# A change to a kernel

A Trainium2 kernel in raw Bass. Each change is traced through the code before it is run; then its result is given, and at the end why.

## The inputs

From the reference program:

~~~python
kernel_name = 'mk_hybrid_d1_jaxref_r4_1fb269'
~~~

The reference program's inputs, by name, type and shape:

~~~text
L0_attn_a_x: float32 [2, 2048, 256]
L0_attn_a_WQ: float32 [256, 256]
L0_attn_a_bQ: float32 [256]
L0_attn_a_WK: float32 [256, 256]
L0_attn_a_bK: float32 [256]
L0_attn_a_WV: float32 [256, 256]
L0_attn_a_bV: float32 [256]
L0_attn_a_WO: float32 [256, 256]
L0_attn_a_bO: float32 [256]
L0_attn_a_WQr: float32 [16, 16]
L0_attn_a_WKr: float32 [16, 16]
L0_attn_b_A_log: float32 [256, 16]
L0_attn_b_D_param: float32 [256]
L0_attn_b_W_bc: float32 [256, 32]
L0_attn_b_W_dt: float32 [256, 64]
L0_attn_b_W_dtproj: float32 [64, 256]
L0_attn_b_b_dtproj: float32 [256]
L0_ffn_router_w: float32 [64, 256]
L0_ffn_w_gate: float32 [64, 256, 192]
L0_ffn_w_up: float32 [64, 256, 192]
L0_ffn_w_down: float32 [64, 192, 256]
L0_ffn_ws_gate_up: float32 [256, 384]
L0_ffn_ws_down: float32 [192, 256]
~~~

## The kernel

This version passes the check below. Parts that the changes do not touch are left out, as marked.

~~~python
from contextlib import ExitStack
import numpy as np
import concourse.bass as bass
from concourse import mybir
F32 = mybir.dt.float32
BF16 = mybir.dt.bfloat16
I32 = mybir.dt.int32
U32 = mybir.dt.uint32
ALU = mybir.AluOpType
ACT = mybir.ActivationFunctionType
AX = mybir.AxisListType
P = 128
BATCH, SEQ, D = 2, 2048, 256
TOK = BATCH * SEQ
TILES = TOK // P
DC = D // P
HEADS, DK = 16, 16
GT = 4
GROUP = GT * P
GROUPS = TOK // GROUP
KT = SEQ // P
QC = SEQ // GROUP
LN_EPS = 1e-5
BANK = 512
EXPERTS, TOP, CAP, FF = 64, 8, 128, 192
FC, FP = 2, 96
ROW = D + EXPERTS
# ... lines 28 to 39 left out
    def sb(self, name, shape, dt=F32):
        return self.ctx.enter_context(self.nc.sbuf_tensor(f"{self.tag}_{name}", shape, dt))
    def ps(self, name, shape, dt=F32):
        return self.ctx.enter_context(self.nc.psum_tensor(f"{self.tag}_{name}", shape, dt))
    def sem(self, name):
        self.sems.append(self.nc.alloc_semaphore(f"{self.tag}_{name}"))
        return self.sems[-1]
# ... lines 47 to 51 left out
    def __init__(self, eng, sem, start=0):
        self.eng, self.sem, self.start, self.n = eng, sem, start, 0
# ... lines 54 to 59 left out
    def __init__(self, eng, turn, a=1, b=0, held=None):
        self.eng, self.turn, self.a, self.b = eng, turn, a, b
# ... lines 62 to 73 left out
def v(x):
    return x.value() if isinstance(x, Step) else x
def early(n, k):
    return isinstance(n, int) and n < k
def turns(eng, body, count, ring, first, last):
    assert (last - first) % ring == 0 and first >= 1
    for n in range(first):
        body(n, n % ring, n // ring, count - 1 - n)
    with eng.Fori(0, (last - first) // ring) as i:
        at = Step(eng, i)
        for n in range(first, first + ring):
            body(at * ring + n, n % ring, at + n // ring, count - last)
    for n in range(last, count):
        body(n, n % ring, n // ring, count - 1 - n)
# ... lines 88 to 111 left out
def phase_qkv(nc, io, x_sb, v_sb, ident, q_dram, k_dram, sums, table):
    with ExitStack() as ctx:
# ... lines 114 to 134 left out
        w_in = m.sem("w_in")
        x_in = m.sem("x_in")
        consts = m.sem("consts")
        cleared = m.sem("cleared")
        blocks = m.sem("blocks")
# ... lines 140 to 147 left out
        turned = m.sem("turned")
# ... lines 149 to 162 left out
        FIRST, LAST = 2, GROUPS - 2
# ... lines 164 to 238 left out
        def _(dve):
# ... lines 240 to 252 left out
            def norm(n):
                own = Chain(dve, dve_own, n * OWN_LN)
                rows = [tile_of(x_sb, v(n * GT) + j) for j in range(GT)]
# ... lines 256 to 341 left out
def phase_attention(nc, v_sb, a_sb, q_dram, k_dram):
    SLOTS = 3
    NH = BATCH * HEADS
    STEPS = QC * KT
    HALF = 8
    GR = STEPS // HALF
    LEAD = KT
    LOADS = 2 * len(Q_PARTS)
    FIRST, LAST = 1, NH - 4
    assert (LAST - FIRST) % SLOTS == 0 and STEPS % SLOTS == 1
    with ExitStack() as ctx:
# ... lines 353 to 369 left out
        O = pO[:, 0:KT * (DK + 1)].rearrange("p (t c d) -> p t c d", c=QC, d=DK + 1)
# ... lines 371 to 373 left out
        consts = m.sem("consts")
# ... lines 375 to 380 left out
        summed = m.sem("summed")
# ... lines 382 to 391 left out
        def heads(eng, head, first=FIRST, last=LAST):
            for n in range(first):
                head(n, n % SLOTS, n // SLOTS, NH - 1 - n)
            with eng.Fori(0, (last - first) // SLOTS) as i:
                at = Step(eng, i)
# ... lines 397 to 451 left out
        def _(act):
# ... lines 453 to 457 left out
            def head(n, s, turn, ahead):
                for g in range(GR):
                    if not (start(n) and g < 2):
                        act.wait_ge(summed, v(GR * n + g - 1))
# ... lines 462 to 471 left out
        def _(dve):
# ... lines 473 to 478 left out
            def negate(n, s):
# ... lines 480 to 483 left out
                dve.tensor_scalar(nm[:, 0, :], mx[:, :], -1.0, None, ALU.mult).then_inc(nm_hi, 1)
                dve.wait_ge(nm_hi, v(n + 1))
                dve.scalar_tensor_tensor(out=nm[:, 1, :], in0=mx[:, :], scalar=-1.0, in1=nm[:, 0, :],
                                         op0=ALU.mult, op1=ALU.subtract).then_inc(nm_ready, 1)
# ... lines 488 to 492 left out
            def normalise(n):
# ... lines 494 to 498 left out
                dve.tensor_tensor(dst.rearrange("p n (c t) d -> p (n c) t d", c=QC),
                                  O[:, :, :, 0:DK].rearrange("p t c d -> p c t d"),
                                  rden[:, :, :].rearrange("p c (t a) -> p c t a", a=1).to_broadcast([P, QC, GT, DK]),
                                  ALU.mult).then_inc(normed, 1)
# ... lines 503 to 525 left out
        def _(pe):
# ... lines 527 to 544 left out
            def values(n, s, g, half):
                if half == 0:
                    pe.wait_ge(expd, v(STEPS * n + HALF * (g + 1)))
# ... lines 548 to 551 left out
                for j in range(QC * half, QC * half + QC):
                    t, c = (HALF * g + j) // QC, j % QC
                    mm = pe.matmul(pA[32 * c:32 * c + DK + 1, :], vh[s][:, t, :],
                                   probs[:, (HALF * g + j) % (2 * HALF), :],
                                   start=(t == 0), stop=(t == KT - 1), skip_group_check=True)
                if half:
                    mm.then_inc(summed, 1)
            def combine(n, last=False):
# ... lines 560 to 564 left out
                for t in range(GT):
                    mm = pe.matmul(O[:, t, :, :].rearrange("p c d -> p (c d)"), acc_sb[:, t * P:(t + 1) * P],
                                   comb[:, :, :].rearrange("p c d -> p (c d)"), start=True, stop=True)
                mm.then_inc(combined, 1)
# ... lines 569 to 603 left out
def phase_attention_out(nc, io, x_sb, a_sb, ident):
    with ExitStack() as ctx:
# ... lines 606 to 608 left out
        rows = m.sb("rows", [P, 2, GT, D])
# ... lines 610 to 612 left out
        w_in = m.sem("w_in")
        staged = m.sem("staged")
        turned = m.sem("turned")
# ... lines 616 to 621 left out
        def _(sp):
            sp.dma_start(wo[:, :, :], io["WO"].rearrange("(c p) n -> p c n", p=P)).then_inc(w_in, 16)
            sp.dma_start(bo[:, :], row_bcast(io["bO"], D)).then_inc(w_in, 16)
        @block.gpsimd
        def _(pool):
            pool.wait_ge(w_in, 32)
            with pool.Fori(0, GROUPS) as g:
                rows_g = x_sb[:, bass.ds(g * GT, GT), :]
                pool.tensor_tensor(rows_g, rows_g,
                                   bo[:, :].rearrange("p (a n) -> p a n", a=1).to_broadcast([P, GT, D]),
                                   ALU.add).then_inc(biased, 1)
        @block.scalar
        def _(act):
            def stage(n, s):
                if not early(n, 2):
                    act.wait_ge(turned, v(n - 1))
                src = a_sb[:, bass.ds(v(n) // QC, 1), :, bass.ds((v(n) % QC) * GT, GT), :]
                act.activation(rows[:, s, :, :].rearrange("p t (h d) -> p h t d", d=DK),
                               src.rearrange("p b h t d -> p (b h) t d"), ACT.Copy).then_inc(staged, 1)
            def group(n, s, turn, ahead):
                act.wait_ge(turned, v(n + 1))
                if not early(n, 2):
                    act.wait_ge(made, v(n * 2 - 2))
                act.activation(aT[:, s, :, :], pT[:, :, :], ACT.Copy).then_inc(aT_ready, 1)
# ... lines 646 to 662 left out
        def _(pe):
            pe.wait_ge(w_in, 32)
            def turn_group(n, s):
# ... lines 666 to 668 left out
                for c in range(DC):
                    for t in range(GT):
                        mm = pe.transpose(pT[:, c, t * P:(t + 1) * P], rows[:, s, t, c * P:(c + 1) * P], ident[:, :])
                mm.then_inc(turned, 1)
            def group(n, s, turn, ahead):
# ... lines 674 to 676 left out
                for j in range(2):
                    if not early(n, 1):
                        pe.wait_ge(added, v(n * 2 + (j - 1)))
                    for t in range(2):
                        for c in range(DC):
                            at = (2 * j + t) * P
                            mm = pe.matmul(pO[:, j, t * D:(t + 1) * D], aT[:, s, c, at:at + P], wo[:, c, :],
                                           start=(c == 0), stop=(c == DC - 1))
                    mm.then_inc(made, 1)
            turn_group(0, 0)
            turns(pe, group, GROUPS, 2, 2, GROUPS - 2)
def phase_route(nc, io, tag, x_sb, ident, table, order, xnT_all):
    G = 4
    N = TILES // G
    HT = TILES // 2
    with ExitStack() as ctx:
        m = Mem(nc, ctx, tag)
        rw = m.sb("rw", [EXPERTS, D])
        rwT = m.sb("rwT", [P, DC, EXPERTS])
        ranki = m.sb("ranki", [P, TILES], I32)
# ... lines 697 to 701 left out
        rows = m.sb("rows", [P, 2, G, ROW])
        xnT = m.sb("xnT", [P, DC, GROUP])
        lg = m.sb("lg", [P, G, EXPERTS])
        less = m.sb("less", [P, G, EXPERTS])
        mx = m.sb("mx", [P, G])
        left = m.sb("left", [P, G, EXPERTS])
        top = m.sb("top", [P, G, TOP])
        mask = m.sb("mask", [P, G, EXPERTS])
        ex = m.sb("ex", [P, G, EXPERTS])
        exm = m.sb("exm", [P, G, EXPERTS])
        den = m.sb("den", [P, G])
        rden = m.sb("rden", [P, G])
        val = m.sb("val", [P, 2, 2, EXPERTS])
# ... lines 715 to 717 left out
        VT = pV[:, 0:2 * P]
        w_in = m.sem("w_in")
        consts = m.sem("consts")
# ... lines 721 to 727 left out
        turned = m.sem("turned")
# ... lines 729 to 740 left out
        FIRST, LAST = 2, N - 2
        @block.sync
        def _(sp):
            sp.dma_start(rw[:, :], io["router_w"]).then_inc(w_in, 16)
            dst = table[0:TOK, :].rearrange("(h t p) c -> p h t c", p=P, h=2)
            def group(n, s, turn, ahead):
                sp.wait_ge(weights, v(n + 1))
                for h in range(2):
                    sp.dma_start(dst[:, h, bass.ds(v(n * 2), 2), :], rows[:, s, 2 * h:2 * h + 2, :])\
                      .then_inc(stored[s], 16)
            turns(sp, group, N, 2, FIRST, LAST)
# ... lines 752 to 754 left out
        def _(pool):
# ... lines 756 to 760 left out
            turns(pool, group, N, 2, FIRST, LAST)
        @block.scalar
        def _(act):
            def copy_xnT(n):
                act.wait_ge(turned, v(n + 1))
                if not early(n, 1):
                    act.wait_ge(logits, v(n))
                act.activation(xnT[:, :, :], pT[:, :, :], ACT.Copy).then_inc(xnT_ready, 1)
                act.activation(xnT_all[:, :, bass.ds(v(n * GROUP), GROUP)], pT[:, :, :], ACT.Copy).then_inc(kept, 1)
# ... lines 770 to 777 left out
            turns(act, group, N, 2, FIRST, LAST)
            act.wait_ge(kept, N)
        @block.vector
        def _(dve):
# ... lines 782 to 784 left out
            dve.tensor_copy(rwT[:, :, :], pT[:, :, 0:EXPERTS]).then_inc(rwT_ready, 1)
# ... lines 786 to 790 left out
            def norm(n, s, turn):
# ... lines 792 to 794 left out
                for q in range(G):
                    dve.tensor_scalar(rows[:, s, q, 0:D], tile_of(x_sb, v(n * 2) + HT * (q // 2) + q % 2),
                                      mom[:, 4, q:q + 1], rstd[:, q:q + 1],
                                      ALU.subtract, ALU.mult).then_inc(xn_ready, 1)
# ... lines 799 to 801 left out
            def group(n, s, turn, ahead):
# ... lines 803 to 810 left out
                dve.tensor_copy(lg[:, :, :].rearrange("p g e -> p (g e)"), pL[:, s, 0:G * EXPERTS]).then_inc(lg_out, 1)
# ... lines 812 to 818 left out
                dve.tensor_tensor(less[:, :, :], lg[:, :, :],
                                  mx[:, :].rearrange("p (g a) -> p g a", a=1).to_broadcast([P, G, EXPERTS]),
# ... lines 821 to 828 left out
                rk = rank[:, :].rearrange("p (h t) -> p h t", h=2)[:, :, bass.ds(v(n * 2), 2)]
                dve.tensor_tensor(val[:, :, :, :].rearrange("p t h e -> p h t e"),
                                  mask[:, :, :].rearrange("p (h t) e -> p h t e", h=2),
                                  rk.rearrange("p h (t a) -> p h t a", a=1).to_broadcast([P, 2, 2, EXPERTS]),
                                  ALU.mult).then_inc(val_ready, 1)
                dve.wait_ge(exp_ready, v(n + 1))
                dve.wait_ge(val_ready, v(n + 1))
                own(dve.tensor_tensor(exm[:, :, :], ex[:, :, :], mask[:, :, :], ALU.mult))
                own.settle()
                own(dve.tensor_reduce(den[:, :], exm[:, :, :], AX.X, ALU.add))
# ... lines 839 to 842 left out
                dve.tensor_tensor(rows[:, s, :, D:ROW], exm[:, :, :],
                                  rden[:, :].rearrange("p (g a) -> p g a", a=1).to_broadcast([P, G, EXPERTS]),
                                  ALU.mult).then_inc(weights, 1)
            def keep_order(n):
                dve.wait_ge(val_turned, v(n + 1))
                dve.tensor_copy(order[:, bass.ds(v(n * 256), 256)], VT).then_inc(val_out, 1)
            moments(0)
            norm(0, 0, 0)
            turns(dve, group, N, 2, FIRST, LAST)
# ... lines 852 to 855 left out
        def _(pe):
            pe.wait_ge(w_in, 16)
            for c in range(DC):
                mm = pe.transpose(pT[:, c, 0:EXPERTS], rw[:, c * P:(c + 1) * P], ident[0:EXPERTS, 0:EXPERTS])
            mm.then_inc(rw_turned, 1)
            pe.wait_ge(rwT_ready, 1)
            def turn_group(n, s):
# ... lines 863 to 865 left out
                for c in range(DC):
                    for q in range(G):
                        mm = pe.transpose(pT[:, c, q * P:(q + 1) * P], rows[:, s, q, c * P:(c + 1) * P], ident[:, :])
                mm.then_inc(turned, 1)
            def logits_of(n, s):
# ... lines 871 to 873 left out
                for q in range(G):
                    for c in range(DC):
                        mm = pe.matmul(pL[:, s, q * EXPERTS:(q + 1) * EXPERTS], xnT[:, c, q * P:(q + 1) * P],
                                       rwT[:, c, :], start=(c == 0), stop=(c == DC - 1))
                mm.then_inc(logits, 1)
            def group(n, s, turn, ahead):
                if ahead:
                    turn_group(n + 1, (s + 1) % 2)
                    logits_of(n + 1, (s + 1) % 2)
                pe.wait_ge(val_ready, v(n + 1))
                if not early(n, 1):
                    pe.wait_ge(val_out, v(n))
                for j in range(2):
                    mm = pe.transpose(VT[:, j * P:(j + 1) * P], val[:, j, :, :].rearrange("p h e -> p (h e)"),
                                      ident[:, :])
                mm.then_inc(val_turned, 1)
            turn_group(0, 0)
            logits_of(0, 0)
# ... lines 892 to 899 stand in the diff
    with ExitStack() as ctx:
        m = Mem(nc, ctx, tag)
        firsts = m.sb("firsts", [P, CAP])
        both = m.sb("both", [EXPERTS, 2 * CAP])
        slots = m.sb("slots", [EXPERTS, CAP])
        sloti = m.sb("sloti", [P, 1], I32)
        slotf = m.sb("slotf", [P, 1])
        found = m.sb("found", [P, EXPERTS])
        empty = m.sb("empty", [P, EXPERTS])
        ids = m.sb("ids", [P, EXPERTS], I32)
        s_wgu = m.sb("s_wgu", [P, DC, 2 * FF])
        s_wd = m.sb("s_wd", [FP, FC, D])
# ... lines 912 to 927 stand in the diff
        pY = m.ps("pY", [P, 2, BANK])
        pI = m.ps("pI", [P, BANK])
        s_bank = [pX[0:FP, 0, :], pX[0:FP, 1, :], pG[0:FP, 0, :], pG[0:FP, 1, :]]
        ids_own = m.sem("ids_own")
        moved = m.sem("moved")
        listed = m.sem("listed")
        ids_turned = m.sem("ids_turned")
        ids_ready = m.sem("ids_ready")
        s_w_in = m.sem("s_w_in")
        s_gated = m.sem("s_gated")
        s_out = m.sem("s_out")
        s_hh_ready = m.sem("s_hh_ready")
# ... lines 940 to 949 stand in the diff
        gated = m.sem("gated")
        silu_ready = m.sem("silu_ready")
        hh_ready = m.sem("hh_ready")
        down = m.sem("down")
# ... lines 954 to 982 stand in the diff
                    rows = x_sb[:, bass.ds(v(n * 2) + HT * h, 2), :]
                    pool.tensor_tensor(rows, rows, s_y[:, h, :].rearrange("p (t d) -> p t d", t=2), ALU.add)\
                        .then_inc(s_added, 1)
            def shared(n, s, turn, ahead):
                for c in range(FC):
                    pool.wait_ge(s_out, v(n * 4 + (c + 3)))
                    if not early(n, 2):
                        pool.wait_ge(s_down, v(n * 2 - 2))
                    pool.tensor_tensor(s_hh[:, s, c, :], s_gu[:, s, c, :], s_gu[:, s, FC + c, :], ALU.mult)\
                        .then_inc(s_hh_ready, 1)
                if not early(n, 1):
                    shared_add(n - 1)
# ... lines 995 to 1027 stand in the diff
        @block.scalar
        def _(act):
            def shared_y(n, h):
                act.wait_ge(s_down, v(n * 2 + (h + 1)))
                if not early(n, 1):
                    act.wait_ge(s_added, v(n * 2 + (h - 1)))
                act.activation(s_y[:, h, :], pY[:, h, :], ACT.Copy).then_inc(s_y_ready, 1)
            def shared(n, s, turn, ahead):
                for f in range(2 * FC):
                    act.wait_ge(s_gated, v(n * 4 + (f + 1)))
                    if not early(n, 2):
                        act.wait_ge(s_hh_ready, v(n * 2 - 2))
                    act.activation(s_gu[:, s, f, :], s_bank[f], ACT.Silu if f < FC else ACT.Copy).then_inc(s_out, 1)
                    if f % 2 and not early(n, 1):
                        shared_y(n - 1, f // 2)
# ... lines 1043 to 1062 stand in the diff
            def largest(out, src):
                for k in range(CAP // TOP):
                    own(dve.max(out[:, k * TOP:(k + 1) * TOP], src))
                    own.settle()
                    if k < CAP // TOP - 1:
                        own(dve.match_replace(src, out[:, k * TOP:(k + 1) * TOP], src, 0.0))
                        own.settle()
            largest(firsts, order[:, :])
            dve.tensor_copy(both[:, 0:CAP], firsts[0:EXPERTS, :]).then_inc(listed, 1)
# ... lines 1072 to 1078 stand in the diff
            own(dve.tensor_scalar(found[:, :], pI[:, 0:EXPERTS], -1.0, float(TOK), ALU.mult, ALU.add))
# ... lines 1080 to 1101 stand in the diff
            def shared_down(n, s, h):
                pe.wait_ge(s_hh_ready, v(n * 2 + 2))
                if not early(n, 1):
                    pe.wait_ge(s_y_ready, v(n * 2 + (h - 1)))
                for q in range(2):
                    for c in range(FC):
                        at = (2 * h + q) * P
                        mm = pe.matmul(pY[:, h, q * D:(q + 1) * D], s_hh[:, s, c, at:at + P], s_wd[:, c, :],
                                       start=(c == 0), stop=(c == FC - 1))
                mm.then_inc(s_down, 1)
            def shared(n, s, turn, ahead):
                for f in range(2 * FC):
                    if not early(n, 1):
                        pe.wait_ge(s_out, v(n * 4 + (f - 3)))
                    for c in range(DC):
                        mm = pe.matmul(s_bank[f], s_wgu[:, c, f * FP:(f + 1) * FP],
                                       xnT_all[:, c, bass.ds(v(n * GROUP), GROUP)],
                                       start=(c == 0), stop=(c == DC - 1))
                    mm.then_inc(s_gated, 1)
                    if f % 2 and not early(n, 1):
                        shared_down(n - 1, (s + 1) % 2, f // 2)
            turns(pe, shared, N, 2, 2, N - 2)
            for h in range(2):
                shared_down(N - 1, (N - 1) % 2, h)
            pe.wait_ge(listed, 2)
# ... lines 1127 to 1168 stand in the diff
        part = m.sb("part", [P, 2, 2, GT, D])
        s_in = [m.sem(f"s_in{s}") for s in range(2)]
        added = m.sem("added")
        stored = m.sem("stored")
        block = ctx.enter_context(nc.Block())
        FIRST, LAST = 2, GROUPS - 2
        def group_of(a, n):
            return a[:, bass.ds(v(n * GT), GT), :]
        @block.sync
        def _(sp):
            def load(n, s):
                if not early(n, 2):
                    sp.wait_ge(added, v((n - 1) * 2))
                for q in range(2):
                    src = sums[q][0:TOK, :].rearrange("(t p) d -> p t d", p=P)
# ... lines 1184 to 1191 left out
            turns(sp, group, GROUPS, 2, FIRST, LAST)
            sp.wait_ge(stored, 16 * GROUPS)
        @block.vector
        def _(dve):
            def group(n, s, turn, ahead):
                dve.wait_ge(s_in[s], v(turn * 32 + 32))
                for q in range(2):
# ... lines 1199 to 1201 left out
                    dve.tensor_tensor(row, row, part[:, s, q, :, :], ALU.add).then_inc(added, 1)
            turns(dve, group, GROUPS, 2, FIRST, LAST)
            dve.wait_ge(added, 2 * GROUPS)
def ffn(nc, io, tag, x_sb, ident, table, sums, out):
    with ExitStack() as ctx:
# ... lines 1207 to 1209 left out
        phase_route(nc, io, tag + "r", x_sb, ident, table, order, xnT_all)
        phase_experts(nc, io, tag + "e", x_sb, ident, order, xnT_all, table, sums)
        if out is not None:
            phase_merge(nc, tag + "m", x_sb, sums, out)
STATES, DT_RANK = 16, 64
BC = 2 * STATES
def phase_ssm_in(nc, io, tag, x_sb, sums, ident, xnT, delta, du, bc3, negA, dcol, sel, bc_dram):
    with ExitStack() as ctx:
# ... lines 1218 to 1245 left out
        w_in = m.sem("w_in")
# ... lines 1247 to 1249 left out
        consts = m.sem("consts")
# ... lines 1251 to 1254 left out
        turned = m.sem("turned")
# ... lines 1256 to 1273 left out
        FIRST, LAST = 2, GROUPS - 2
        def cols(a, n):
            at = bass.ds(v(n * GROUP), GROUP)
            return a[:, :, at] if len(a.shape) == 3 else a[:, at]
        @block.sync
        def _(sp):
            def load(n, s):
                if not early(n, 2):
                    sp.wait_ge(merged, v(n * 2 - 2))
                for q in range(2):
                    src = sums[q][0:TOK, :].rearrange("(t p) d -> p t d", p=P)
                    sp.dma_start(part[:, s, q, :, :], src[:, bass.ds(v(n * GT), GT), :]).then_inc(s_in[s], 16)
            load(0, 0)
            sp.dma_start(wdt[:, :, :], io["W_dt"].rearrange("(c p) r -> p c r", p=P)).then_inc(w_in, 16)
            sp.dma_start(wdp[:, :], io["W_dtproj"]).then_inc(w_in, 16)
            with nc.allow_non_contiguous_dma(reason="short rows of small weights"):
                for r in range(3):
                    sp.dma_start(wbc[:, :, BC * r:BC * r + BC],
                                 io["W_bc"].rearrange("(c p) n -> p c n", p=P)).then_inc(w_in, 16)
                sp.dma_start(bcol[:, :], io["b_dtproj"].rearrange("(c p) -> p c", p=P)).then_inc(w_in, 16)
                sp.dma_start(dcol[:, :], io["D_param"].rearrange("(c p) -> p c", p=P)).then_inc(w_in, 16)
                sp.dma_start(alog[:, :, :], io["A_log"].rearrange("(c p) n -> p c n", p=P)).then_inc(w_in, 16)
            def group(n, s, turn, ahead):
# ... lines 1297 to 1299 left out
                sp.dma_start(bc_dram[:, bass.ds(v(n * GROUP), GROUP)], bc_row[:, s, :]).then_inc(row_stored[s], 16)
            turns(sp, group, GROUPS, 2, FIRST, LAST)
# ... lines 1302 to 1304 left out
        def _(pool):
# ... lines 1306 to 1312 left out
            def merge(n, s, turn):
                pool.wait_ge(s_in[s], v(turn * 32 + 32))
                rows = x_sb[:, bass.ds(v(n * GT), GT), :]
                for q in range(2):
                    if q:
                        pool.wait_ge(merged, v(n * 2 + 1))
                    pool.tensor_tensor(rows, rows, part[:, s, q, :, :], ALU.add).then_inc(merged, 1)
            def product(n):
                pool.wait_ge(delta_ready, v(n + 1))
                pool.wait_ge(xnT_ready, v(n * 2 + 2))
                pool.tensor_tensor(cols(du, n), cols(delta, n), cols(xnT, n), ALU.mult).then_inc(du_ready, 1)
# ... lines 1324 to 1332 left out
            turns(pool, group, GROUPS, 2, FIRST, LAST)
# ... lines 1334 to 1337 left out
        def _(act):
            act.wait_ge(w_in, 16 * 8)
            act.activation(alog[:, :, :], alog[:, :, :], ACT.Exp).then_inc(a_ready, 1)
            def copy_xnT(n):
                act.wait_ge(turned, v(n + 1))
                act.activation(cols(xnT, n), pT[:, :, :], ACT.Copy).then_inc(xnT_ready, 2)
            def group(n, s, turn, ahead):
# ... lines 1345 to 1347 left out
                act.activation(low[:, :], pL[0:DT_RANK, :], ACT.Copy).then_inc(low_ready, 1)
# ... lines 1349 to 1351 left out
                act.activation(bc_hi[:, :], pB[0:3 * BC, :], ACT.Copy).then_inc(hi_ready, 1)
                if not early(n, 2):
                    act.wait_ge(row_stored[s], v(turn * 16))
                act.activation(bc_row[:, s, :], pB[0:BC, :], ACT.Copy).then_inc(row_ready, 1)
                act.wait_ge(hi_ready, v(n + 1))
                act.activation(cols(bc3, n)[0:BC, :], bc_hi[0:BC, :], ACT.Copy).then_inc(hi_placed, 1)
# ... lines 1358 to 1376 left out
        def _(dve):
            dve.wait_ge(a_ready, 1)
            dve.tensor_scalar(negA[:, :, :], alog[:, :, :], -1.0, None, ALU.mult).then_inc(a_ready, 1)
            dve.wait_ge(consts, 1)
            OWN_LN, OWN_BC, OWN_SOFT = 10, 2, 3
            def norm(n):
# ... lines 1383 to 1387 left out
                if not early(n, 1):
                    dve.wait_ge(turned, v(n))
                for j in range(GT):
                    dve.tensor_scalar(xn[:, j, :], tile_of(x_sb, v(n * GT) + j), mom[:, 4, j:j + 1], rstd[:, j:j + 1],
                                      ALU.subtract, ALU.mult).then_inc(xn_ready, 1)
            def group(n, s, turn, ahead):
# ... lines 1394 to 1404 left out
                dve.tensor_copy(cols(bc3, n)[BC:2 * BC, :], bc_mid[BC:2 * BC, :]).then_inc(bc_ready, 1)
# ... lines 1406 to 1423 left out
                dve.tensor_tensor(cols(delta, n), fixed[:, :, :], pos[:, :, :], ALU.add).then_inc(delta_ready, 1)
# ... lines 1425 to 1430 left out
        def _(pe):
            pe.wait_ge(w_in, 16 * 8)
            def turn_group(n):
# ... lines 1434 to 1436 left out
                for c in range(DC):
                    for q in range(GT):
                        mm = pe.transpose(pT[:, c, q * P:(q + 1) * P], xn[:, q, c * P:(c + 1) * P], ident[:, :])
                mm.then_inc(turned, 1)
            def group(n, s, turn, ahead):
# ... lines 1442 to 1444 left out
                for c in range(DC):
                    mm = pe.matmul(pL[0:DT_RANK, :], wdt[:, c, :], cols(xnT, n)[:, c, :],
                                   start=(c == 0), stop=(c == DC - 1))
                mm.then_inc(projected, 1)
                if not early(n, 1):
                    pe.wait_ge(bc_ready, v(n * 2))
                for c in range(DC):
                    mm = pe.matmul(pB[0:3 * BC, :], wbc[:, c, :], cols(xnT, n)[:, c, :],
                                   start=(c == 0), stop=(c == DC - 1))
                mm.then_inc(projected, 1)
# ... lines 1455 to 1457 left out
                for c in range(DC):
                    mm = pe.matmul(pD[:, c, :], wdp[:, c * P:(c + 1) * P], low[:, :], start=True, stop=True)
                mm.then_inc(dt_done, 1)
# ... lines 1461 to 1464 left out
def phase_scan(nc, tag, ident, xnT, delta, du, bc3, negA, dcol, sel, bc_dram):
# ... lines 1466 to 1472 left out
    with ExitStack() as ctx:
# ... lines 1474 to 1482 left out
        pY = m.ps("pY", [P, DC, BANK])
        consts = m.sem("consts")
# ... lines 1485 to 1493 left out
        summed = m.sem("summed")
        y_ready = m.sem("y_ready")
# ... lines 1496 to 1505 left out
        def at(b, k):
# ... lines 1507 to 1530 left out
        def _(pool):
            for i, sem in enumerate(from_one):
                pool.memset(begun[:, i:i + 1], 0.0).then_inc(sem, 1)
            pool.memset(begun[:, 7:8], 0.0).then_inc(consts, 1)
            def inputs(b, k):
# ... lines 1536 to 1545 left out
                pool.tensor_tensor(bh[k % H_RING][:, :, :], du[:, :, col(b, k)],
                                   b_sb[s][:, :].rearrange("p (a n) -> p a n", a=1).to_broadcast([P, DC, SPAN]),
                                   ALU.mult).then_inc(bx_ready, 1)
            def outputs(b, k):
# ... lines 1550 to 1553 left out
                pool.wait_ge(summed, b * STEPS + ((0 if before is None else before + 1) + 1))
                pool.tensor_tensor(hc[hc_slot(k)][:, :, :], bh[k % H_RING][:, :, :],
                                   c_sb[i % C_RING][:, :].rearrange("p (a n) -> p a n", a=1)
                                   .to_broadcast([P, DC, SPAN]), ALU.mult).then_inc(hc_pool, 1)
# ... lines 1558 to 1566 left out
        def _(act):
# ... lines 1568 to 1575 left out
            def keep(b, k):
                act.wait_ge(h_ready, b * (DC * STEPS) + (DC * (k + 1) + 1))
                act.activation(carry[:, :, k % STATES:k % STATES + 1], bh[k % H_RING][:, :, SPAN - 1:SPAN],
                               ACT.Copy).then_inc(kept, 1)
# ... lines 1580 to 1587 left out
        def _(dve):
            dve.wait_ge(consts, 1)
            def scans(b, k):
# ... lines 1591 to 1594 left out
                for c in range(DC):
                    i = DC * k + c
                    dve.wait_ge(decay_ready, b * (DC * STEPS) + (i + 1))
                    dve.tensor_tensor_scan(bh[k % H_RING][:, c, :], pD[:, i % D_RING, :], bh[k % H_RING][:, c, :],
                                           0.0 if k < STATES else carry[:, c, n:n + 1],
                                           ALU.mult, ALU.add).then_inc(h_ready, 1)
# ... lines 1601 to 1624 left out
        def _(pe):
# ... lines 1626 to 1631 left out
            def total(b, k):
# ... lines 1633 to 1639 left out
                for c in range(DC):
                    mm = pe.matmul(pY[:, c, :], ident[:, :], hc[hc_slot(k)][:, c, :],
# ... lines 1642 to 1651 left out
def phase_ssm_out(nc, tag, x_sb, yT, ident):
    with ExitStack() as ctx:
        m = Mem(nc, ctx, tag)
        y = m.sb("y", [P, 2, DC, 2 * P])
        pY = m.ps("pY", [P, 2, BANK])
        staged = m.sem("staged")
        turned = m.sem("turned")
# ... lines 1659 to 1669 left out
        def _(dve):
            def pair(n, s, turn, ahead):
                dve.wait_ge(turned, v(n + 1))
                rows = x_sb[:, bass.ds(v(n * 2), 2), :]
# ... lines 1674 to 1678 left out
        def _(pe):
            def pair(n, s, turn, ahead):
# ... lines 1681 to 1683 left out
                for t in range(2):
                    for c in range(DC):
                        mm = pe.transpose(pY[:, s, t * D + c * P:t * D + (c + 1) * P],
# ... lines 1687 to 1703 left out
def build(nc, io, out):
    q_dram = nc.dram_tensor("query_parts", [3, BATCH * D, SEQ], BF16, kind="Internal").ap()
    k_dram = nc.dram_tensor("key_parts", [3, BATCH * D, SEQ], BF16, kind="Internal").ap()
    table = nc.dram_tensor("token_table", [TOK + P, ROW], F32, kind="Internal").ap()
    sums = [nc.dram_tensor(f"expert_sum{i}", [TOK + P, D], F32, kind="Internal").ap() for i in range(4)]
    nc.disable_value_cache = True
    with ExitStack() as ctx:
        m = Mem(nc, ctx, "all")
        ident = m.sb("ident", [P, P])
# ... lines 1713 to 1728 left out
def kernel(**inputs):
# ... lines 1730 to 1732 left out
    arrays, io = {}, {}
    for prefix, names in NAMES.items():
        for name in names:
            a = np.ascontiguousarray(inputs[prefix + name])
            arrays[f"in_{name}"] = a
            io[name] = nc.dram_tensor(f"in_{name}", a.shape, mybir.dt.from_np(a.dtype), kind="ExternalInput").ap()
# ... lines 1739 to 1742 left out
~~~

## The check

Each version is built for the chip and then run in the instruction-level simulator with its race detector on. The run must end, and the outputs must be finite and agree with the reference within bounds. A version can fail by a data race, a semaphore race, a deadlock, NaN or inf, wrong values, a read of memory that it has not written, or a refusal by the build. The simulator fills memory that was never written with NaN and refuses most reads of bytes that still belong to an earlier tile. The race detector takes semaphore waits and drains, with what follows from them, as order. Queue order serves between TensorE's matmuls and transposes, except in the row-tile case below; on another engine it does not order a compute instruction's write after an earlier compute instruction's read, whatever the distance. It also counts as data races, when nothing orders them, two engines on one PSUM bank and 32-partition quadrant, reads included; two matmuls from different row tiles of one tiling mode into one bank and quadrant; and two Pool instructions in which different Q7 cores both read or both write the same 16 partitions, the cores being counted from each operand's start partition. A wait on an engine's compute instruction covers its earlier compute instructions. Most reads of SBUF or PSUM bytes last written under another tensor's name are refused, padding included.

## Change 1, to the kernel above

~~~diff
--- before.py
+++ after.py
@@ -892,8 +892,9 @@
             turns(pe, group, N, 2, FIRST, LAST)
 def phase_experts(nc, io, tag, x_sb, ident, order, xnT_all, table, sums):
     R = 6
+    WR = 10
     LEAD = 4
-    HALF = 16 * R // 2
+    H, BLOCKS = FF // 3, 3
     G = 4
     N = TILES // G
     HT = TILES // 2
@@ -912,16 +913,12 @@
         s_gu = m.sb("s_gu", [FP, 2, 2 * FC, GROUP])
         s_hh = m.sb("s_hh", [FP, 2, FC, GROUP])
         s_y = m.sb("s_y", [P, 2, 2 * D])
-        wg = m.sb("wg", [P, R, DC, FF])
-        wu = m.sb("wu", [P, R, DC, FF])
-        wd = m.sb("wd", [FP, R, FC, D])
-        idx = [m.sb(f"idx{s}", [P, 1], I32) for s in range(R)]
+        wgu = m.sb("wgu", [P, WR, DC, 2 * FF])
+        wd = m.sb("wd", [P, WR, 2, D])
         xg = [m.sb(f"xg{s}", [P, ROW]) for s in range(R)]
-        zero = m.sb("zero", [P, 1], I32)
-        stood = m.sb("stood", [P, 2], I32)
         xT = m.sb("xT", [P, 2, DC * P])
-        sg = m.sb("sg", [FP, 2, FC * P])
-        hh = m.sb("hh", [FP, 2, FC * P])
+        sg = m.sb("sg", [P, 2, BLOCKS * CAP])
+        hh = m.sb("hh", [P, 2, 2, CAP])
         y = [m.sb(f"y{s}", [P, D]) for s in range(R)]
         pX = m.ps("pX", [P, 2, BANK])
         pG = m.ps("pG", [P, 2, BANK])
@@ -940,10 +937,9 @@
         s_down = m.sem("s_down")
         s_y_ready = m.sem("s_y_ready")
         s_added = m.sem("s_added")
-        w_in = [m.sem(f"w_in{s}") for s in range(R)]
+        w_in = [m.sem(f"w_in{s}") for s in range(WR)]
         consts = m.sem("consts")
-        stands = m.sem("stands")
-        idx_ready = m.sem("idx_ready")
+        padded = m.sem("padded")
         x_in = [m.sem(f"x_in{s}") for s in range(R)]
         turned = m.sem("turned")
         xT_ready = m.sem("xT_ready")
@@ -954,29 +950,28 @@
         y_ready = m.sem("y_ready")
         summed = [m.sem(f"summed{s}") for s in range(2)]
         block = ctx.enter_context(nc.Block())
-        FIRST = R + 1
-        LAST = FIRST + (EXPERTS - FIRST - LEAD) // R * R
         @block.sync
         def _(sp):
             sp.dma_start(s_wgu[:, :, :], io["ws_gate_up"].rearrange("(c p) n -> p c n", p=P)).then_inc(s_w_in, 16)
             sp.dma_start(s_wd[:, :, :], io["ws_down"].rearrange("(c p) n -> p c n", p=FP)).then_inc(s_w_in, 16)
-            def expert(n, s, turn, ahead):
-                if isinstance(n, int) and n == R:
+            sp.wait_ge(padded, 1)
+            for n in range(EXPERTS):
+                w = n % WR
+                if n == WR:
                     sp.wait_ge(listed, 1)
                     sp.dma_start(both[:, CAP:2 * CAP], firsts[EXPERTS:P, :]).then_inc(moved, 16)
-                if not early(n, R):
-                    sp.wait_ge(down, v(n - (R - 1)))
-                for name, tile in (("w_gate", wg), ("w_up", wu)):
-                    sp.dma_start(tile[:, s, :, :], io[name][bass.ds(v(n), 1), :, :]
-                                 .rearrange("e (p c) f -> p (e c) f", c=DC)).then_inc(w_in[s], 16)
-                sp.dma_start(wd[:, s, :, :], io["w_down"][bass.ds(v(n), 1), :, :]
-                             .rearrange("e (p c) f -> p (e c) f", c=FC)).then_inc(w_in[s], 16)
-            turns(sp, expert, EXPERTS, R, FIRST, LAST)
+                if n >= WR:
+                    sp.wait_ge(down, n - WR + 1)
+                for k, name in enumerate(("w_gate", "w_up")):
+                    sp.dma_start(wgu[:, w, :, k * FF:(k + 1) * FF], io[name][n].rearrange("(p c) f -> p c f", c=DC))                      .then_inc(w_in[w], 16)
+                rows = io["w_down"][n].rearrange("(p r) d -> p r d", r=BLOCKS)
+                sp.dma_start(wd[0:H, w, :, :], rows[:, 0:2, :]).then_inc(w_in[w], 16)
+                sp.dma_start(wd[H:P, w, 0, :], rows[:, 2, :]).then_inc(w_in[w], 16)
         @block.gpsimd
         def _(pool):
-            pool.memset(zero[:, :], 0).then_inc(consts, 1)
+            pool.memset(wd[H:P, :, 1, :], 0.0).then_inc(padded, 1)
+            pool.memset(hh[H:P, :, 1, :], 0.0).then_inc(padded, 1)
             pool.iota(sloti[:, :], [[0, 1]], base=0, channel_multiplier=1).then_inc(consts, 1)
-            pool.wait_ge(consts, 2)
             def shared_add(n):
                 for h in range(2):
                     pool.wait_ge(s_y_ready, v(n * 2 + (h + 1)))
@@ -995,33 +990,24 @@
             turns(pool, shared, N, 2, 2, N - 2)
             shared_add(N - 1)
             pool.wait_ge(ids_ready, 1)
-            def stand(k):
-                return pool.tensor_tensor(stood[:, k:k + 1], zero[:, :], zero[:, :], ALU.add)
-            def gather(n, s, turn):
-                pool.tensor_tensor(idx[s][:, :], ids[:, bass.ds(v(n), 1)], zero[:, :], ALU.add).then_inc(idx_ready, 1)
-                pool.wait_ge(idx_ready, v(n + 1))
-                if not early(n, R):
-                    pool.wait_ge(y_ready, v(n - (R - 1)))
-                stand(0)
-                pool.indirect_dma_start(out=xg[s][:, :], out_offset=None, in_=table[:, :],
-                                        in_offset=bass.IndirectOffsetOnAxis(ap=idx[s][:, 0:1], axis=0))\
-                    .then_inc(x_in[s], 16)
-            def expert(n, s, turn, ahead):
-                if not early(n, 2):
-                    pool.wait_ge(summed[s % 2], v(turn * HALF + 16 * (s // 2)))
-                if ahead >= LEAD:
-                    gather(n + LEAD, (s + LEAD) % R, turn + (s + LEAD) // R)
-                pool.wait_ge(y_ready, v(n + 1))
-                if not early(n, 1):
-                    pool.wait_ge(stands, v(n))
-                stand(1).then_inc(stands, 1)
-                pool.indirect_dma_start(out=sums[s % 2][:, :],
-                                        out_offset=bass.IndirectOffsetOnAxis(ap=idx[s][:, 0:1], axis=0),
-                                        in_=y[s][:, :], in_offset=None, compute_op=ALU.add)\
-                    .then_inc(summed[s % 2], 16)
+            def gather(n):
+                if n >= R:
+                    pool.wait_ge(y_ready, n - R + 1)
+                pool.indirect_dma_start(out=xg[n % R][:, :], out_offset=None, in_=table[:, :],
+                                        in_offset=bass.IndirectOffsetOnAxis(ap=ids[:, n:n + 1], axis=0))\
+                    .then_inc(x_in[n % R], 16)
             for n in range(LEAD):
-                gather(n, n, 0)
-            turns(pool, expert, EXPERTS, R, FIRST, LAST)
+                gather(n)
+            for n in range(EXPERTS):
+                if n + LEAD < EXPERTS:
+                    gather(n + LEAD)
+                pool.wait_ge(y_ready, n + 1)
+                if n >= 2:
+                    pool.wait_ge(summed[n % 2], 16 * (n // 2))
+                pool.indirect_dma_start(out=sums[n % 2][:, :],
+                                        out_offset=bass.IndirectOffsetOnAxis(ap=ids[:, n:n + 1], axis=0),
+                                        in_=y[n % R][:, :], in_offset=None, compute_op=ALU.add)\
+                    .then_inc(summed[n % 2], 16)
             pool.wait_ge(s_added, 2 * N)
             for q in range(2):
                 pool.wait_ge(summed[q], 16 * EXPERTS // 2)
@@ -1043,20 +1029,21 @@
             turns(act, shared, N, 2, 2, N - 2)
             for h in range(2):
                 shared_y(N - 1, h)
-            def copy_x(n, q):
-                act.wait_ge(turned, v(n + 1))
-                if not early(n, 2):
-                    act.wait_ge(gated, v(n - 1))
-                act.activation(xT[:, q, :], pX[:, q, 0:DC * P], ACT.Copy).then_inc(xT_ready, 1)
-            def expert(n, s, turn, ahead):
-                if ahead:
-                    copy_x(n + 1, (s + 1) % 2)
-                act.wait_ge(gated, v(n + 1))
-                if not early(n, 2):
-                    act.wait_ge(hh_ready, v(n - 1))
-                act.activation(sg[:, s % 2, :], pG[0:FP, s % 2, 0:FC * P], ACT.Silu).then_inc(silu_ready, 1)
-            copy_x(0, 0)
-            turns(act, expert, EXPERTS, R, FIRST, LAST)
+            def copy_x(n):
+                act.wait_ge(turned, n + 1)
+                if n >= 2:
+                    act.wait_ge(gated, n - 1)
+                act.activation(xT[:, n % 2, :], pX[:, n % 2, 0:DC * P], ACT.Copy).then_inc(xT_ready, 1)
+            copy_x(0)
+            for n in range(EXPERTS):
+                if n + 1 < EXPERTS:
+                    copy_x(n + 1)
+                act.wait_ge(gated, n + 1)
+                if n >= 2:
+                    act.wait_ge(hh_ready, 2 * (n - 1))
+                act.activation(sg[H:P, n % 2, 0:2 * CAP], pG[0:H, n % 2, 0:2 * CAP], ACT.Silu).then_inc(silu_ready, 1)
+                act.activation(sg[H:P, n % 2, 2 * CAP:3 * CAP], pG[0:H, n % 2, 2 * CAP:3 * CAP],
+                               ACT.Silu).then_inc(silu_ready, 1)
         @block.vector
         def _(dve):
             own = Chain(dve, ids_own)
@@ -1072,7 +1059,7 @@
             dve.wait_ge(listed, 1)
             dve.wait_ge(moved, 16)
             largest(slots, both[:, :])
-            dve.wait_ge(consts, 2)
+            dve.wait_ge(consts, 1)
             dve.tensor_copy(slotf[:, :], sloti[:, :]).then_inc(listed, 1)
             dve.wait_ge(ids_turned, 1)
             dve.wait_ge(listed, 2)
@@ -1080,22 +1067,26 @@
             own(dve.tensor_scalar(empty[:, :], pI[:, 0:EXPERTS], 0.0, slotf[:, 0:1], ALU.is_equal, ALU.mult))
             own.settle()
             dve.tensor_tensor(ids[:, :], found[:, :], empty[:, :], ALU.add).then_inc(ids_ready, 1)
-            def weigh(n, s, turn):
-                dve.wait_ge(down, v(n + 1))
-                if not early(n, R):
-                    dve.wait_ge(summed[s % 2], v(turn * HALF + (16 * (s // 2 + 1) - HALF)))
-                dve.tensor_scalar(y[s][:, :], pY[:, s % 2, 0:D], xg[s][:, bass.ds(v(n + D), 1)], None,
+            def weigh(n):
+                dve.wait_ge(down, n + 1)
+                if n >= R:
+                    dve.wait_ge(summed[n % 2], 16 * ((n - R) // 2 + 1))
+                dve.tensor_scalar(y[n % R][:, :], pY[:, n % 2, 0:D], xg[n % R][:, D + n:D + n + 1], None,
                                   ALU.mult).then_inc(y_ready, 1)
-            def expert(n, s, turn, ahead):
-                dve.wait_ge(silu_ready, v(n + 1))
-                if not early(n, 2):
-                    dve.wait_ge(down, v(n - 1))
-                dve.tensor_tensor(hh[:, s % 2, :], sg[:, s % 2, :], pG[0:FP, s % 2, FC * P:2 * FC * P],
+            dve.wait_ge(padded, 2)
+            for n in range(EXPERTS):
+                q = n % 2
+                dve.wait_ge(silu_ready, 2 * n + 1)
+                if n >= 2:
+                    dve.wait_ge(down, n - 1)
+                dve.tensor_tensor(hh[0:H, q, :, :].rearrange("p c n -> p (c n)"), sg[H:P, q, 0:2 * CAP],
+                                  pG[H:P, q, 0:2 * CAP], ALU.mult).then_inc(hh_ready, 1)
+                dve.wait_ge(silu_ready, 2 * n + 2)
+                dve.tensor_tensor(hh[H:P, q, 0, :], sg[H:P, q, 2 * CAP:3 * CAP], pG[H:P, q, 2 * CAP:3 * CAP],
                                   ALU.mult).then_inc(hh_ready, 1)
-                if not early(n, 1):
-                    weigh(n - 1, (s - 1) % R, turn + (s - 1) // R)
-            turns(dve, expert, EXPERTS, R, FIRST, LAST)
-            weigh(EXPERTS - 1, (EXPERTS - 1) % R, (EXPERTS - 1) // R)
+                if n >= 1:
+                    weigh(n - 1)
+            weigh(EXPERTS - 1)
         @block.tensor
         def _(pe):
             pe.wait_ge(s_w_in, 32)
@@ -1127,42 +1118,41 @@
             pe.transpose(pI[:, 0:EXPERTS], slots[:, :], ident[0:EXPERTS, 0:EXPERTS]).then_inc(ids_turned, 1)
             pe.wait_ge(s_out, 4 * N)
             pe.wait_ge(s_y_ready, 2 * N)
-            def turn_x(n, s, turn):
-                pe.wait_ge(x_in[s], v(turn * 16 + 16))
-                if not early(n, 2):
-                    pe.wait_ge(xT_ready, v(n - 1))
-                cols = xg[s][:, 0:D].rearrange("t (p c) -> t c p", c=DC)
+            def turn_x(n):
+                pe.wait_ge(x_in[n % R], 16 * (n // R + 1))
+                if n >= 2:
+                    pe.wait_ge(xT_ready, n - 1)
+                cols = xg[n % R][:, 0:D].rearrange("t (p c) -> t c p", c=DC)
                 for c in range(DC):
-                    mm = pe.transpose(pX[:, s % 2, c * P:(c + 1) * P], cols[:, c, :], ident[:, :])
+                    mm = pe.transpose(pX[:, n % 2, c * P:(c + 1) * P], cols[:, c, :], ident[:, :])
                 mm.then_inc(turned, 1)
-            def down_product(n, s):
-                pe.wait_ge(hh_ready, v(n + 1))
-                if not early(n, 2):
-                    pe.wait_ge(y_ready, v(n - 1))
-                for c in range(FC):
-                    mm = pe.matmul(pY[:, s % 2, 0:D], hh[:, s % 2, c * P:(c + 1) * P], wd[:, s, c, :],
-                                   start=(c == 0), stop=(c == FC - 1))
+            def down_product(n):
+                pe.wait_ge(hh_ready, 2 * (n + 1))
+                if n >= 2:
+                    pe.wait_ge(y_ready, n - 1)
+                for c in range(2):
+                    mm = pe.matmul(pY[:, n % 2, 0:D], hh[:, n % 2, c, :], wd[:, n % WR, c, :],
+                                   start=(c == 0), stop=(c == 1))
                 mm.then_inc(down, 1)
-            def expert(n, s, turn, ahead):
-                if ahead:
-                    turn_x(n + 1, (s + 1) % R, turn + (s + 1) // R)
-                pe.wait_ge(xT_ready, v(n + 1))
-                pe.wait_ge(w_in[s], v(turn * 48 + 48))
-                if not early(n, 2):
-                    pe.wait_ge(hh_ready, v(n - 1))
-                for k, w in enumerate((wg, wu)):
-                    cols = w[:, s, :, :].rearrange("p c (f k) -> p c k f", k=FC)
-                    for f in range(FC):
-                        for c in range(DC):
-                            at = (FC * k + f) * P
-                            mm = pe.matmul(pG[0:FP, s % 2, at:at + P], cols[:, c, f, :],
-                                           xT[:, s % 2, c * P:(c + 1) * P], start=(c == 0), stop=(c == DC - 1))
+            turn_x(0)
+            pe.wait_ge(padded, 2)
+            for n in range(EXPERTS):
+                w, q = n % WR, n % 2
+                if n + 1 < EXPERTS:
+                    turn_x(n + 1)
+                pe.wait_ge(xT_ready, n + 1)
+                pe.wait_ge(w_in[w], 64 * (n // WR + 1))
+                if n >= 2:
+                    pe.wait_ge(hh_ready, 2 * (n - 1))
+                blocks = wgu[:, w, :, :].rearrange("p c (n r) -> p c r n", r=BLOCKS)
+                for k in range(BLOCKS):
+                    for c in range(DC):
+                        mm = pe.matmul(pG[:, q, k * CAP:(k + 1) * CAP], blocks[:, c, k, :], xT[:, q, c * P:(c + 1) * P],
+                                       start=(c == 0), stop=(c == DC - 1))
                 mm.then_inc(gated, 1)
-                if not early(n, 1):
-                    down_product(n - 1, (s - 1) % R)
-            turn_x(0, 0, 0)
-            turns(pe, expert, EXPERTS, R, FIRST, LAST)
-            down_product(EXPERTS - 1, (EXPERTS - 1) % R)
+                if n >= 1:
+                    down_product(n - 1)
+            down_product(EXPERTS - 1)
 def phase_merge(nc, tag, x_sb, sums, out):
     with ExitStack() as ctx:
         m = Mem(nc, ctx, tag)
~~~

### Trace

1. Hunks in order.
- Constants: `WR = 10`, `H, BLOCKS = 64, 3`; `HALF` goes.
- Buffers: `wg`, `wu` become `wgu` [128, 10, 2, 384]; `wd` [128, 10, 2, 256]; `sg` [128, 2, 384]; `hh` [128, 2, 2, 128]; `idx`, `zero`, `stood` go.
- Semaphores: ten `w_in`, new `padded`; `stands`, `idx_ready` go.
- SP: unrolled loop, four DMAs per expert, wait on `padded`.
- Pool: two memsets, gather and scatter indexed from `ids[:, n:n + 1]`, `stand` ops removed.
- ACT: two Silu per expert, `pG[0:H]` to `sg[H:P]`.
- DVE: `consts` wait 1; two products per expert; `weigh` unrolled.
- PE: three 128-wide blocks into `pG[:, q]`; down product over 128 partitions.

2. Layout. Column j of `wgu` is gate for j < 192, up otherwise. `"p c (n r) -> p c r n"` gives block k, partition n column 3n + k. For n < 64 that is gate feature 3n + k (at most 191); for n = 64 + p it is 192 + 3p + k, the up feature 3p + k. So `pG[0:64]` holds gate and `pG[64:128]` up of the same features. `hh[0:H, q, c]` gets features 3p + c for c = 0, 1; `hh[H:P, q, 0]` gets 3p + 2. `wd[0:H, w, c]` takes `rows[:, c]`, row 3p + c; `wd[H:P, w, 0]` row 3p + 2. `hh[H:P, :, 1]` and `wd[H:P, :, 1]` are zeros from the memsets. The contraction sums all 192 features once.

3. PSUM. `pG[:, q]` is one bank; 384 of 512 columns are used. Block k finishes both c before block k + 1 starts, so the later `start=True` clears bits of finished groups only and leaves data.

4. `padded` producers. Pool increments twice: `wd` memset, then `hh` memset. SP waits for 1, which covers the `wd` memset; SP's DMAs write `wd[0:H]` and `wd[H:P, w, 0]`, bytes disjoint from the memset in any case. DVE and PE wait for 2 before the expert loops. Do the two memsets conflict across Q7 cores? Both start at partition 64 and span 64 partitions, so counted from the start partition core k of each touches the same 16 partitions: same cores, different tensors. The following `iota` writes `sloti` from partition 0, so partitions 64–79 are written by core 4 there and by core 0 in the memsets, with no wait between them. The check counts two Pool instructions in which different cores both write the same 16 partitions. Whether it needs the same bytes or counts different tensors is not stated; this stays open.

5. The same pairing with the later Pool instructions. The old code had `pool.wait_ge(consts, 2)` after the iota; it is gone. The first `shared` product writes `s_hh[:, s, c, :]`, partitions 0–95 from partition 0, after only `wait_ge(s_out, 3)`, which follows from PE's `s_w_in` wait and nothing of `padded` (SP's wait on `padded` comes after the shared-weight DMAs). Partitions 64–95 are written by cores 4 and 5 there, and by cores 0 and 1 in the memsets. The check's wording lists this case beside the PSUM bank case, "both read or both write the same 16 partitions", which includes read against read; a read-read pair carries no data hazard, so the rule concerns partitions, not bytes. On that reading the `hh` memset against the `iota` is a counted race: memset core 0 and iota core 4 both write partitions 64–79, unordered. The Trainium skill, "GPSIMD Engine Reference", states that consecutive Pool instructions are no barrier between cores.

6. ACT two Silus reading PSUM against DVE. Expert 0: ACT issues Silu A (`pG[0:64, 0, 0:256]`, `silu_ready` 1) and Silu B (`pG[0:64, 0, 256:384]`, `silu_ready` 2). DVE waits `silu_ready` ≥ 1 and reads `pG[64:128, 0, 0:256]` while Silu B may run. Same bank, but ACT is on quadrants 0–1 and DVE on 2–3; the Trainium skill, "PSUM — Partial Sum Buffer", allows different quadrants of one bank. The quadrant split closes it. SBUF: B writes `sg[H:P, q, 256:384]`, DVE reads columns 0:256.

7. Partition shifts. The first product has `sg` and `pG` from partition 64 and output from 0, 64 partitions; only one input is SBUF, so the two-SBUF-input rule does not apply. Silu moves 0–63 to 64–127. Starts are quadrant-aligned; the Trainium skill does not say that such a shift is refused.

8. Reuse waits. `hh_ready` reaches 2(n + 1) after expert n. PE rewrites `pG[:, q]` after `hh_ready` ≥ 2(n − 1): n = 2 needs 2, both products of expert 0, which follow `silu_ready` 2. ACT rewrites `sg` behind the same count. DVE rewrites `hh` after `down` ≥ n − 1; the second product is issued behind that same wait. `down_product(63)` waits 128, the total. `pY` rewrite waits `y_ready` ≥ n − 1.

9. Weights. Four DMAs give 64 per use: n = 0 waits 64, n = 10 waits 128, n = 63 slot 3 waits 448 after seven loads. SP reloads slot w after `down` ≥ n − 9: n = 10 needs `down` 1, expert 0's down product, issued after its gate matmuls and after PE's wait on 64. The `both` DMA at n = 10 comes before the first `down` wait, so no cycle forms.

10. Gather and scatter. `ids` is written by DVE; `pool.wait_ge(ids_ready, 1)` precedes every use. `gather(6)` waits `y_ready` 1, which covers `weigh(0)` and, through `down`, `turn_x(0)` and its `x_in` wait. Scatter n = 2 waits `summed[0]` ≥ 16; n = 63 waits `summed[1]` ≥ 496; totals are 512. `weigh(6)` waits `summed[0]` ≥ 16, scatter 0; scatter 2 may raise the count later, but it is issued only after Pool's own wait for 16. `weigh(7)` waits `summed[1]` ≥ 16. The index operand is now a column slice with offset; the Trainium skill does not say whether that is refused. The removed `stand` ops carried waits in the `Fori` form; each wait now stands directly before the DMA.

11. `consts` has one increment, the iota, and DVE waits 1 before reading `sloti`.

12. Space. `wgu` 30,720 B and `wd` 20,480 B replace 18,432 + 12,288 B; `sg` adds 1,024 B: about 21 KiB of growth. The allocations in `build` and `ffn` are left out, so the total cannot be formed.

13. Weighing. Layout, counts and banks close in steps 2, 3, 6, 8–11. Steps 4 and 5 leave the memsets from partition 64 unordered against the `iota` and the first `s_hh` product from partition 0, on every schedule, early in the phase. If the detector counts by partitions, the forecast is a data race; if it needs shared bytes, the version passes, barring space or operand refusal. The partition reading fits the wording better.

Verdict before the run: it fails with a data race (chance of passing: 40 in 100).

### Result

The version failed with a data race.

~~~text
RaceCondition: Serialization hazard (Pool instruction with Q7 core 0 writing SBUF partitions 64-79 then Pool instruction with Q7 core 4 writing SBUF partitions 64-79): the earlier instruction is Pool instruction #116 and engine Pool is only synchronized with Pool instructions through #114 when the current instruction issues; two Q7 cores both reading, or both writing, the same 16 SBUF partitions at the same time can corrupt data and hang the Pool engine (seen on trn2 hardware). Make the Pool engine wait for the earlier instruction's completion before it issues the current one.
Earlier instruction:
I-12769 :  PL Memset out=[dt.float32@f1e_hh_set+32896:[[512, 64], [256, 2], [1, 128]]] mode=Const constant=0  update:S[f1e_padded]++1
Current instruction:
I-12770 :  PL Iota out=[dt.int32@f1e_sloti_set:[[1, 128], [1, 1]]] pattern=[[0, 1]] base=0 channel_multiplier=1  update:S[f1e_consts]++1
~~~

## Trying a fix

Steps 4 and 5 found this fault: #116 is the `hh` memset, whose core 0 writes partitions 64-79, and core 4 of the `iota` follows. One Pool wait for both `padded` increments before the `iota` also orders the later `s_hh` products.

~~~diff
--- before.py
+++ after.py
@@ -972,4 +972,5 @@
             pool.memset(wd[H:P, :, 1, :], 0.0).then_inc(padded, 1)
             pool.memset(hh[H:P, :, 1, :], 0.0).then_inc(padded, 1)
+            pool.wait_ge(padded, 2)
             pool.iota(sloti[:, :], [[0, 1]], base=0, channel_multiplier=1).then_inc(consts, 1)
             def shared_add(n):
~~~

`padded` reaches 2 from the two memsets alone, so the wait cannot deadlock, and both are complete before the `iota` issues. The `iota`, `s_hh` products and `shared_add` all start at partition 0, so each core keeps its own partitions. Steps 8 to 10 hold on counts. What remains is a fault hidden behind the early stop: the `ids` column as an indirect offset, or the 64-partition shifts in the Silu and product lines. Chance of passing: 85 in 100.

The patched version passed the check.

The run confirms that the patched version builds, ends and agrees with the reference in the simulator; it was not run on a chip. The patch cures the fault: the Pool queue holds the `iota` until both memsets are complete. It gives up only their overlap with the `iota` and what follows it on that queue, and keeps the whole change. The printed lines show no other place to mend.

## Why change 1 failed

The rule comes from the check and the message: two Pool instructions must be ordered when different Q7 cores both read or both write the same 16 partitions, cores counted from each operand's start partition, whatever the tensor. In the original kernel the memset ahead of the iota was `zero[:, :]`, from partition 0, so the same core served each 16 partitions in both.

The Trainium skill, "GPSIMD Engine Reference", confirms that consecutive Pool instructions are no barrier between cores.

The trace in hindsight. Steps 4 and 5 decided it, and they hold: step 5 read the rule as one of partitions, not bytes, and named the reported pair. The first result settles step 4's doubt: different tensors count. The patched version settles, for the build and the simulator, the shifts of step 7, the sliced index of step 10 and the space of step 12, which rested on left-out allocations. Step 5's second pairing, the memsets against the first `s_hh` product, is closed by the same wait, which stands between them on the Pool queue.

To carry over. When a change adds a Pool compute instruction, moves an operand's start partition or removes a Pool wait, compare the cores, counted from each operand's start, with those of the earlier and later Pool compute instructions on the same partitions, in any tensor. Where different cores both read or both write 16 of them, look for a Pool-side wait on the earlier instruction's completion between the two; a wait on another engine orders the Pool queue only if the Pool queue then waits on something that follows it.
